# A change to a kernel

A Trainium2 kernel in raw Bass. Each change is traced through the code before it is run; then its result is given, and at the end why.

## The kernel

This version passes the check below. Parts that the changes do not touch are left out, as marked.

~~~python
from contextlib import ExitStack
import concourse.bass as bass
from concourse import mybir
ALU = mybir.AluOpType
ACT = mybir.ActivationFunctionType
AX = mybir.AxisListType
F32 = mybir.dt.float32
BF16 = mybir.dt.bfloat16
I32 = mybir.dt.int32
U32 = mybir.dt.uint32
LN_EPS = 1e-5
MASKED = -1e30
def loop_by(unroll, eng, count, step):
    rest = count % unroll
    for n in range(unroll + rest):
        step(n, n % unroll)
    with eng.Fori(1, count // unroll) as i:
        for n in range(rest, rest + unroll):
            step(unroll * i + n, n % unroll)
def fusion_program(nc, x, txt, ln1_g, ln1_b, w_patch, b_patch, ln2_g, ln2_b, cls_token, pos_emb,
                   w_attn, w_proj, gate_w, w1, b1, w2, b2, out):
    B, C, HH, _ = x.shape
    S, E = txt.shape[1:]
    PS = 16
    G = HH // PS
    T = 1 + G * G + S
    R = B * G
    PD = C * PS * PS
    PC = PD // 128
    EC = E // 128
    H, DK = 16, E // 16
    X, _, F = w1.shape
# ... lines 33 to 40 left out
    HG = 4
    NG = H // HG
    sorted_rows = nc.dram_tensor("sorted_rows", [NBLK * SLOT, ROW], F32)
    patch_rows = nc.dram_tensor("patch_rows", [R, G, E], F32)
    out_rows = out.rearrange("b t d -> (b t) d")
    with ExitStack() as ctx:
        def sb(name, shape, dt=F32):
            return ctx.enter_context(nc.sbuf_tensor(name, shape, dt))
        def sem(name):
            return ctx.enter_context(nc.semaphore(name))
# ... lines 51 to 54 left out
        def carver(room):
            taken = [0]
            def carve(width):
                taken[0] += width
                assert taken[0] <= room.shape[1]
                return room[:, taken[0] - width:taken[0]]
            return carve
        carve = carver(experts[:, X - 4:X - 1, :].rearrange("p e n -> p (e n)"))
        px = carve(C * PS * HH).rearrange("p (c n) -> p c n", c=C)[0:R]
        pxn = carve(2 * PD).rearrange("p (s n) -> p s n", s=2)[0:R]
        w_patch_sb = carve(PC * E).rearrange("p (c e) -> p c e", c=PC)
        w_nat = carve(4 * EC * E).rearrange("p (n e) -> p n e", n=4 * EC)
        b1_nat = carve(128)[0:X * FC]
        probs = experts[:, X - 1, 0:2 * H * T].rearrange("p (s h t) -> p s h t", s=2, h=H)[0:T]
        WORK = 7184
        work = sb("work", [128, WORK])
        carve = carver(work[:, :])
        pxT = carve(2 * PC * R).rearrange("p (s c r) -> p s c r", s=2, c=PC)
        pz = carve(2 * E).rearrange("p (s n) -> p s n", s=2)[0:R]
        b_patch_bc = carve(E)[0:R]
        ln2_g_bc = carve(E)[0:R]
        ln2_b_bc = carve(E)[0:R]
        pos_bc = carve(G * E).rearrange("p (w n) -> p w n", w=G)[0:R]
        cls_pos = carve(2 * E).rearrange("p (s n) -> p s n", s=2)[0:1]
        carve = carver(work[:, :])
# ... lines 80 to 87 stand in the diff
        x2 = carve(4 * E).rearrange("p (s n) -> p s n", s=2)[0:T]
        x2T = carve(EC * T).rearrange("p (k t) -> p k t", k=EC)
        carve = carver(work[:, :])
        hid = carve(2 * F).rearrange("p (s n) -> p s n", s=2)
        actT = carve(2 * F).rearrange("p (s c t) -> p s c t", s=2, c=FC)
        blk_out = carve(2 * E).rearrange("p (s n) -> p s n", s=2)
        blkT = carve(2 * E).rearrange("p (s c t) -> p s c t", s=2, c=EC)
        blk_in = carve(RING * ROW).rearrange("p (s n) -> p s n", s=RING)
        attn_w = sb("attn_w", [128, EC * 3 * E + EC * E])
        w_attnT = attn_w[:, 0:EC * 3 * E].rearrange("p (k n) -> p k n", k=EC)
        w_projT = attn_w[:, EC * 3 * E:].rearrange("p (k n) -> p k n", k=EC)
        b2_bc = attn_w[:, 0:X * E].rearrange("p (x e) -> p x e", x=X)
        gate_sb = sb("gate_sb", [128, EC, X])
        b1T = sb("b1T", [128, X * FC])
        ident = sb("ident", [128, 128])
        ident_bf = sb("ident_bf", [T, T], BF16)
# ... lines 104 to 112 stand in the diff
        px_six = sb("px_six", [R, G, C, 6])
        pz_six = sb("pz_six", [R, G, 6])
        pmv = sb("pmv", [R, G, 2])
        prs = sb("prs", [R, G, 2])
        zmv = sb("zmv", [R, G, 2])
        zrs = sb("zrs", [R, G, 2])
        six1 = sb("six1", [T, B, 6])
# ... lines 120 to 124 left out
        smax = sb("smax", [T, 2, H])
        rsum = sb("rsum", [T, H])
        logits = sb("logits", [T, B, X])
# ... lines 128 to 143 left out
        pos = sb("pos", [T, B], I32)
# ... lines 145 to 147 left out
        blk_ex = sb("blk_ex", [1, NBLK], I32)
        empty_row = sb("empty_row", [128, ROW])
        ones_f = sb("ones_f", [T, X])
        bank = [ctx.enter_context(nc.psum_tensor(f"bank{i}", [128, 512], F32)) for i in range(8)]
# ... lines 152 to 157 left out
        ld_tok = sem("ld_tok")
        ld_w = [sem(f"ld_w{e}") for e in range(X)]
        st_patch = [sem("st_patch0"), sem("st_patch1")]
        st_empty = sem("st_empty")
        st_rows = sem("st_rows")
        ld_blk = [sem(f"ld_blk{s}") for s in range(RING)]
        ld_b2 = sem("ld_b2")
# ... lines 165 to 172 stand in the diff
        px_rstd = sem("px_rstd")
        px_norm = sem("px_norm")
        px_T = sem("px_T")
        px_Tcopied = sem("px_Tcopied")
        pz_ps = sem("pz_ps")
        pz_biased = sem("pz_biased")
        pz_stats = sem("pz_stats")
# ... lines 180 to 188 left out
        wT_ps = sem("wT_ps")
        wT_copied = sem("wT_copied")
        ln1_chain = sem("ln1_chain")
        ln1_stats = sem("ln1_stats")
        ln1_pool = sem("ln1_pool")
        xn_scaled = sem("xn_scaled")
        xn_ready = sem("xn_ready")
# ... lines 196 to 202 stand in the diff
        max_done = sem("max_done")
        shifted = sem("shifted")
        exp_done = sem("exp_done")
        pT_ps = sem("pT_ps")
        pT_copied = sem("pT_copied")
        pv_ps = sem("pv_ps")
        rsum_done = sem("rsum_done")
        o_done = sem("o_done")
        oT_ps = sem("oT_ps")
        oT_copied = sem("oT_copied")
        proj_ps = sem("proj_ps")
        resid_done = sem("resid_done")
        ln2_chain = sem("ln2_chain")
        ln2_stats = sem("ln2_stats")
        ln2_pool = sem("ln2_pool")
        x2n_ready = sem("x2n_ready")
        x2_kept = sem("x2_kept")
        x2T_ps = sem("x2T_ps")
        x2T_copied = sem("x2T_copied")
        logit_ps = sem("logit_ps")
        logit_kept = sem("logit_kept")
# ... lines 224 to 231 left out
        blkT_ps = sem("blkT_ps")
        blkT_copied = sem("blkT_copied")
        hid_ps = sem("hid_ps")
        hid_copied = sem("hid_copied")
        hidT_ps = sem("hidT_ps")
        gelu_done = sem("gelu_done")
        y_ps = sem("y_ps")
# ... lines 239 to 262 stand in the diff
        @block.sync
        def _(sp):
            xv = x.rearrange("b c (h p) w -> c b h (p w)", p=PS)
            for c in range(C):
                sp.dma_start(px[:, c, :], xv[c]).then_inc(ld_x[c], 16)
            sp.dma_start(rows[T - S:T, :, RES:RES + E], txt.rearrange("b s e -> s b e")).then_inc(ld_txt, 16)
            sp.wait_ge(cls_done, 1)
            sp.dma_start(rows[0:1, :, RES:RES + E], cls_pos[:, 0:1, :].to_broadcast([1, B, E])).then_inc(ld_txt, 16)
            for w in range(G):
                sp.wait_ge(pz_done, w + 1)
                sp.dma_start(patch_rows[:, w, :], pz[:, w % 2, :]).then_inc(st_patch[w % 2], 16)
            for par in range(2):
                sp.wait_ge(st_patch[par], 8 * G)
            sp.dma_start(rows[1:1 + G * G, :, RES:RES + E],
# ... lines 277 to 281 left out
            sp.wait_ge(pT_ps, NG * B)
# ... lines 283 to 286 left out
            def load_block(k, slot):
                if not early(k, RING):
# ... lines 289 to 293 left out
        def _(pool):
            pool.memset(ident[:, :], 0.0).then_inc(pool_chain, 1)
            pool.memset(ident_bf[:, :], 0.0).then_inc(pool_chain, 1)
            pool.memset(mask_bf[:, :, :], 0.0).then_inc(pool_chain, 1)
            pool.memset(before[:, :], 1.0).then_inc(pool_chain, 1)
            pool.memset(ones_bf[:, :], 1.0).then_inc(pool_const, 1)
            pool.memset(ones_f[:, :], 1.0).then_inc(pool_const, 1)
# ... lines 301 to 307 stand in the diff
                               base=0, pattern=[[-1, T]], channel_multiplier=1).then_inc(pool_const, 1)
            pool.affine_select(out=mask_bf[:, :, :], in_=mask_bf[:, :, :], compare_op=ALU.is_ge, fill=MASKED,
# ... lines 310 to 316 stand in the diff
                      allow_small_or_imprecise_dtypes=True).then_inc(pool_const, 1)
            pool.iota(blk_no[:, :], pattern=[[1, NBLK]], base=0, channel_multiplier=0,
                      allow_small_or_imprecise_dtypes=True).then_inc(pool_const, 1)
            pool.iota(rows[:, :, TOK].bitcast(I32), pattern=[[T, B]], base=0, channel_multiplier=1)\
                .then_inc(pool_const, 1)
            pool.iota(empty_row[:, TOK:TOK + 1].bitcast(I32), pattern=[[0, 1]], base=NOBODY,
                      channel_multiplier=0).then_inc(pool_const, 1)
            pool.memset(rows[:, :, TOK + 1:ROW], 0.0).then_inc(pool_const, 1)
            pool.wait_ge(pool_const, 14)
            for k in range(NBLK):
                pool.dma_start(sorted_rows[k * SLOT:(k + 1) * SLOT, :], empty_row[:, :]).then_inc(st_empty, 16)
            def rstd(mv, rs, chain, base):
                n, m, _ = mv.shape
                pool.tensor_tensor(rs[:, :, 1], mv[:, :, 1], eps[0:n, 0:m], ALU.add).then_inc(chain, 1)
                pool.wait_ge(chain, base + 1)
                pool.tensor_tensor(rs[:, :, 0], rs[:, :, 1], minus_half[0:n, 0:m], ALU.pow).then_inc(chain, 1)
                pool.wait_ge(chain, base + 2)
                return pool.tensor_tensor(rs[:, :, 1], mv[:, :, 0], rs[:, :, 0], ALU.mult)
            pool.wait_ge(ld_patch, PATCH_LOADS)
            for w in range(G):
                ins = pool.tensor_tensor(pos_bc[:, w, :], pos_bc[:, w, :], ln2_b_bc, ALU.add)
            ins.then_inc(posb_done, 1)
            for w in range(G + 2):
                if w < G:
# ... lines 341 to 345 left out
            for par in range(2):
                pool.wait_ge(st_patch[par], 8 * G)
            pool.wait_ge(ld_txt, 32)
            pool.memset(v_aug[:, :, :, :], 1.0).then_inc(v_ones, 1)
            def ln1_rstd(n):
                g = slice(LN1_GROUPS[n].start, LN1_GROUPS[n].stop)
# ... lines 352 to 354 left out
            def normalise(n, par):
                pool.tensor_tensor(xn[:, par, :], rows[:, n, RES:RES + E],
                                   rs1[:, n, 0:1].to_broadcast([T, E]), ALU.mult).then_inc(xn_scaled, 1)
                pool.wait_ge(xn_scaled, n + 1)
                pool.tensor_tensor(xn[:, par, :], xn[:, par, :],
                                   rs1[:, n, 1:2].to_broadcast([T, E]), ALU.subtract).then_inc(xn_ready, 1)
            ln1_rstd(0)
# ... lines 362 to 371 stand in the diff
                    pool.wait_ge(ln2_pool, 4 * b + 3)
                    if not early(b, 2):
                        pool.wait_ge(x2T_ps, b - 1)
                    pool.tensor_tensor(x2[:, par, 0:E], x2[:, par, RES:RES + E],
                                       rs2[:, par, 0:1].to_broadcast([T, E]), ALU.mult).then_inc(ln2_pool, 1)
                    pool.wait_ge(ln2_pool, 4 * b + 4)
                    pool.tensor_tensor(x2[:, par, 0:E], x2[:, par, 0:E],
                                       rs2[:, par, 1:2].to_broadcast([T, E]), ALU.subtract).then_inc(x2n_ready, 1)
                    pool.wait_ge(x2n_ready, b + 1)
                    pool.tensor_copy(rows[:, b, 0:2 * E], x2[:, par, :]).then_inc(x2_kept, 1)
            attention_steps(pool, attention)
            pool.wait_ge(st_empty, 16 * NBLK)
            pool.wait_ge(x2_kept, B)
            pool.wait_ge(resid_done, B)
# ... lines 386 to 404 left out
        def _(act):
# ... lines 406 to 417 left out
            pos_v = pos_emb[0, 1:1 + G * G, :].rearrange("(a h w) e -> a h (w e)", a=1, w=G)
            act.dma_start(pos_bc.rearrange("r w e -> r (w e)"), pos_v.to_broadcast([B, G, G * E]))\
# ... lines 420 to 424 left out
            act.dma_start(gate_sb[:, :, :], gate_w.rearrange("(k p) x -> p k x", p=128)).then_inc(ld_const, 16)
            act.dma_start(b1_nat[:, :], b1.rearrange("x (c p) -> (x c) p", p=128)).then_inc(ld_const, 16)
            act.wait_ge(ld_patch, PATCH_LOADS)
            def patch_evict(w, par):
                act.wait_ge(px_T, w + 1)
                if not early(w, 2):
                    act.wait_ge(pz_ps, w - 1)
                for c in range(PC):
                    src = bank[2 * par + c // 3][:, (c % 3) * R:(c % 3 + 1) * R]
                    ins = act.activation(pxT[:, par, c, :], src, ACT.Identity,
                                         bias=pg[:, 1, c // 2, c % 2:c % 2 + 1],
                                         scale=pg[:, 0, c // 2, c % 2:c % 2 + 1])
                ins.then_inc(px_Tcopied, 1)
            loop_by(2, act, G, patch_evict)
            for n in range(3 * EC + EC):
                act.wait_ge(wT_ps, n + 1)
                dst = w_attnT[:, :, n * 128:(n + 1) * 128] if n < 3 * EC else \
                    w_projT[:, :, (n - 3 * EC) * 128:(n - 3 * EC + 1) * 128]
                act.activation(dst, bank[6][:, 0:EC * 128].rearrange("p (k n) -> p k n", k=EC),
# ... lines 444 to 459 stand in the diff
                        act.wait_ge(pv_ps, b)
# ... lines 461 to 481 stand in the diff
                        act.wait_ge(pv_ps, f - 1)
# ... lines 483 to 505 stand in the diff
            act.wait_ge(blk_ex_done, 1)
            def expert(k, par):
                e = act.value_load(blk_ex[0:1, bass.ds(k, 1)], min_val=0, max_val=X - 1)
                for c in range(FC):
                    if c % 4 == 0:
                        act.wait_ge(hidT_ps, 2 * k + c // 4 + 1)
                        if not early(k, 2):
                            act.wait_ge(y_ps, k - 1)
                    ins = act.activation(actT[:, par, c, :], bank[4 + c // 4][:, c % 4 * 128:(c % 4 + 1) * 128],
# ... lines 515 to 519 left out
        def _(pe):
            pe.wait_ge(pool_const, 7)
            def patch_T(w, par):
                pe.wait_ge(px_norm, w + 1)
                if not early(w, 2):
                    pe.wait_ge(px_Tcopied, w - 1)
                for c in range(PC):
                    ins = pe.transpose(bank[2 * par + c // 3][:, (c % 3) * R:(c % 3 + 1) * R],
                                       pxn[:, par, c * 128:(c + 1) * 128], ident[0:R, 0:R])
                ins.then_inc(px_T, 1)
            def patch_mm(w, par):
                pe.wait_ge(px_Tcopied, w + 1)
                if not early(w, 2):
                    pe.wait_ge(pz_biased, w - 1)
                for c in range(PC):
                    ins = pe.matmul(bank[4 + par][0:R, 0:E], pxT[:, par, c, :], w_patch_sb[:, c, :],
# ... lines 536 to 541 left out
            with pe.Fori(1, G // 2) as i:
# ... lines 543 to 546 left out
            patch_mm(G - 1, 1)
            for n in range(4 * EC):
# ... lines 549 to 551 left out
                    pe.wait_ge(wT_copied, n)
                for k in range(EC):
                    ins = pe.transpose(bank[6][:, k * 128:(k + 1) * 128],
                                       w_nat[:, n, k * 128:(k + 1) * 128], ident[:, :])
                ins.then_inc(wT_ps, 1)
            pe.wait_ge(wT_copied, 4 * EC)
# ... lines 558 to 589 stand in the diff
                                            xnT[:, par, k, :], start=(k == 0), stop=(k == EC - 1))
                    ins.then_inc(qk_ps, 1)
# ... lines 592 to 659 stand in the diff
            pe.matmul(bank[0][0:T, 0:B * X], before[:, :], picks, start=True, stop=False)
            for d in range(1, B):
                ins = pe.matmul(bank[0][0:T, d * X:B * X], ones_bf[:, :], picks[:, 0:(B - d) * X],
                                start=False, stop=(d == B - 1))
            pe.matmul(bank[1][0:T, 0:B * X], ones_bf[:, :], picks, start=True, stop=True).then_inc(rank_ps, 1)
            pe.wait_ge(blk_ex_done, 1)
            for e in range(X):
                pe.wait_ge(ld_w[e], 32)
            def block_T(k, slot):
                pe.wait_ge(ld_blk[slot], 16 // RING * (k - slot) + 16)
                if not early(k, 1):
                    pe.wait_ge(blkT_copied, k)
                for c in range(EC):
                    ins = pe.transpose(bank[6][:, c * 128:(c + 1) * 128],
                                       blk_in[:, slot, c * 128:(c + 1) * 128], ident[:, :])
                ins.then_inc(blkT_ps, 1)
            def hidden(k, par):
                e = pe.value_load(blk_ex[0:1, bass.ds(k, 1)], min_val=0, max_val=X - 1)
                pe.wait_ge(blkT_copied, k + 1)
                if not early(k, 2):
                    pe.wait_ge(hid_copied, 2 * (k - 1))
                for n in range(F // 512):
                    for c in range(EC):
                        ins = pe.matmul(bank[2 * par + n][:, :], blkT[:, par, c, :],
# ... lines 684 to 686 left out
            def hidden_T(k, par):
                for n in range(2):
                    pe.wait_ge(hid_copied, 2 * k + n + 1)
                    if not early(k, 1):
                        pe.wait_ge(gelu_done, 2 * k + n - 1)
                    for c in range(FC // 2):
                        ins = pe.transpose(bank[4 + n][:, c * 128:(c + 1) * 128],
                                           hid[:, par, (4 * n + c) * 128:(4 * n + c + 1) * 128], ident[:, :])
                    ins.then_inc(hidT_ps, 1)
            def down(k, par):
                e = pe.value_load(blk_ex[0:1, bass.ds(k, 1)], min_val=0, max_val=X - 1)
                if not early(k, 1):
                    pe.wait_ge(y_biased, k)
                for c in range(FC):
                    if c % 4 == 0:
                        pe.wait_ge(gelu_done, 2 * k + c // 4 + 1)
                    ins = pe.matmul(bank[7][:, 0:E], actT[:, par, c, :], w2_sb[:, bass.ds(e, 1), c, :],
# ... lines 704 to 712 left out
            block_T(0, 0)
            hidden(0, 0)
            block_T(1, 1)
            loop_by(RING, pe, NBLK - 2, turn)
            turn(NBLK - 2, 0, more=False)
            hidden_T(NBLK - 1, 1)
# ... lines 719 to 729 stand in the diff
            def patch_stats(w):
                for c in range(C):
                    if w == 0:
                        dve.wait_ge(ld_x[c], 16)
                    ins = dve.bn_stats(px_six[:, w, c, :], patches[:, c, w])
                ins.then_inc(p_chain, 1)
                dve.wait_ge(p_chain, w + 1)
                dve.bn_aggr(pmv[:, w, :], px_six[:, w, :, :]).then_inc(px_stats, 1)
            def patch_norm(w):
# ... lines 739 to 741 left out
                dve.tensor_scalar(pxn[:, w % 2, :].rearrange("r (c p q) -> r c p q", c=C, p=PS),
                                  patches[:, :, w], prs[:, w, 0:1], prs[:, w, 1:2],
                                  ALU.mult, ALU.subtract).then_inc(px_norm, 1)
            def proj_stats(w):
# ... lines 746 to 748 left out
                dve.tensor_tensor(pz[:, w % 2, :], bank[4 + w % 2][0:R, 0:E], b_patch_bc, ALU.add)\
                   .then_inc(pz_biased, 1)
                dve.wait_ge(pz_biased, w + 1)
# ... lines 752 to 754 left out
            def proj_norm(w):
                z = pz[:, w % 2, :]
                dve.wait_ge(pz_rstd, w + 1)
                dve.tensor_scalar(z, z, zrs[:, w, 0:1], zrs[:, w, 1:2], ALU.mult, ALU.subtract).then_inc(pz_chain, 1)
                dve.wait_ge(pz_chain, 3 * w + 2)
                dve.tensor_tensor(z, z, ln2_g_bc, ALU.mult).then_inc(pz_chain, 1)
# ... lines 761 to 764 left out
            for w in range(G + 2):
                if w + 1 < G:
                    patch_stats(w + 1)
                if w < G:
# ... lines 769 to 773 left out
            dve.wait_ge(ld_tok, 16)
            for n, entries in enumerate(LN1_GROUPS):
                for b in entries:
                    ins = dve.bn_stats(six1[:, b, :], rows[:, b, RES:RES + E])
                ins.then_inc(ln1_chain, 1)
                dve.wait_ge(ln1_chain, n + 1)
# ... lines 780 to 789 stand in the diff
                    if not early(b, 1):
                        dve.wait_ge(oT_ps, b)
                    dve.tensor_tensor(o_sb.rearrange("p (h d) -> p h d", h=H), ov[:, :, 0:DK],
# ... lines 793 to 809 stand in the diff
                    if not early(b, 2):
                        dve.wait_ge(x2_kept, b - 1)
# ... lines 812 to 824 stand in the diff
            steps = [0]
            def then(ins):
                steps[0] += 1
                ins.then_inc(r_chain, 1)
                dve.wait_ge(r_chain, steps[0])
            over_x = lambda v: v.unsqueeze(2).to_broadcast([T, B, X])
            over_b = lambda v: v.unsqueeze(1).to_broadcast([T, B, X])
            dve.wait_ge(logit_kept, B)
            then(dve.tensor_reduce(lmax[:, :], logits[:, :, :], AX.X, ALU.max))
            dve.tensor_tensor(lexp[:, :, :], logits[:, :, :], over_x(lmax[:, :]), ALU.subtract)\
               .then_inc(l_shifted, 1)
            then(dve.tensor_tensor(lkey[:, :, :], logits[:, :, :], over_x(lmax[:, :]), ALU.is_equal))
            then(dve.scalar_tensor_tensor(out=lkey[:, :, :], in0=lkey[:, :, :], scalar=float(-X),
                                          in1=over_b(expert_no[:, :]), op0=ALU.mult, op1=ALU.add))
            then(dve.tensor_reduce(lfirst[:, :], lkey[:, :, :], AX.X, ALU.min))
            then(dve.tensor_tensor(chosen[:, :, :], lkey[:, :, :], over_x(lfirst[:, :]), ALU.is_equal))
            dve.tensor_copy(chosen_bf[:, :, :], chosen[:, :, :]).then_inc(chosen_done, 1)
            dve.wait_ge(rank_ps, 1)
            then(dve.tensor_reduce(count[:, :], bank[1][0:T, 0:B * X].rearrange("p (b x) -> p x b", b=B),
                                   AX.X, ALU.add))
            then(dve.tensor_tensor(many[:, :, :], count[:, :].unsqueeze(2).to_broadcast([T, X, NFULL]),
                                   filled[:, :].unsqueeze(1).to_broadcast([T, X, NFULL]), ALU.is_gt))
            then(dve.tensor_reduce(nblk[:, :], many[:, :, :], AX.X, ALU.add))
            then(dve.tensor_tensor_scan(blk_end[:, :], ones_f[:, :], nblk[:, :], 0.0, ALU.mult, ALU.add))
            then(dve.tensor_tensor(start[:, :], blk_end[:, :], nblk[:, :], ALU.subtract))
            then(dve.tensor_scalar(start[:, :], start[:, :], float(SLOT), None, ALU.mult))
            then(dve.tensor_tensor(slot_of[:, :, :], bank[0][0:T, 0:B * X].rearrange("p (b x) -> p b x", b=B),
                                   over_b(start[:, :]), ALU.add))
            then(dve.tensor_tensor(slot_of[:, :, :], slot_of[:, :, :], chosen[:, :, :], ALU.mult))
            then(dve.tensor_reduce(pos_f[:, :], slot_of[:, :, :], AX.X, ALU.add))
            dve.tensor_copy(pos[:, :], pos_f[:, :]).then_inc(pos_done, 1)
            dve.wait_ge(l_exp, 1)
            then(dve.tensor_reduce(lsum[:, :], lexp[:, :, :], AX.X, ALU.add))
            dve.reciprocal(rows[:, :, WGT], lsum[:, :]).then_inc(weight_done, 1)
            then(dve.tensor_tensor(blk_cmp[:, :, :], blk_no[:, :].unsqueeze(2).to_broadcast([1, NBLK, X]),
                                   blk_end[0:1, :].unsqueeze(1).to_broadcast([1, NBLK, X]), ALU.is_ge))
            then(dve.tensor_reduce(blk_ex_f[:, :], blk_cmp[:, :, :], AX.X, ALU.add))
            dve.tensor_scalar(blk_ex[:, :], blk_ex_f[:, :], float(X - 1), None, ALU.min).then_inc(blk_ex_done, 1)
            dve.wait_ge(blk_ex_done, 1)
            dve.wait_ge(ld_b2, 16)
            def copy_block(k, par):
                dve.wait_ge(blkT_ps, k + 1)
                if not early(k, 2):
                    dve.wait_ge(hid_ps, 2 * (k - 1))
                dve.tensor_copy(blkT[:, par, :, :], bank[6][:, 0:E].rearrange("p (c t) -> p c t", c=EC))\
                   .then_inc(blkT_copied, 1)
            def copy_hidden(k, par):
                for n in range(2):
                    dve.wait_ge(hid_ps, 2 * k + n + 1)
                    if not early(k, 2):
                        dve.wait_ge(hidT_ps, 2 * (k - 2) + n + 1)
                    dve.tensor_copy(hid[:, par, n * 512:(n + 1) * 512], bank[2 * par + n][:, :])\
                       .then_inc(hid_copied, 1)
            def finish_block(k, slot):
# ... lines 879 to 882 left out
                if not early(k, 2):
                    dve.wait_ge(st_out[par], 8 * (k - par))
                dve.tensor_tensor(y, bank[7][:, 0:E], b2_bc[:, e, :], ALU.add).then_inc(y_biased, 1)
                dve.wait_ge(y_biased, k + 1)
                dve.wait_ge(ld_blk[slot], 16 // RING * (k - slot) + 16)
                dve.scalar_tensor_tensor(out=y, in0=y, scalar=blk_in[:, slot, WGT:WGT + 1],
                                         in1=blk_in[:, slot, RES:RES + E], op0=ALU.mult, op1=ALU.add)\
# ... lines 890 to 923 left out
~~~

## The check

Each version is built for the chip and then run in the instruction-level simulator with its race detector on. The run must end, and the outputs must be finite and agree with the reference within bounds. A version can fail by a data race, a semaphore race, a deadlock, NaN or inf, wrong values, a read of memory that it has not written, or a refusal by the build. The simulator fills memory that was never written with NaN and refuses most reads of bytes that still belong to an earlier tile.

## Change 1, to the kernel above

~~~diff
--- before.py
+++ after.py
@@ -80,8 +80,8 @@
         probsT = carve(H * T).rearrange("p (h t) -> p h t", h=H)[0:T]
         xn = carve(2 * E).rearrange("p (s n) -> p s n", s=2)[0:T]
         xnT = carve(2 * EC * T).rearrange("p (s k t) -> p s k t", s=2, k=EC)
-        qT = carve(2 * EC * T).rearrange("p (s k t) -> p s k t", s=2, k=EC)
-        kT_split = carve(2 * EC * 2 * T).rearrange("p (s k o t) -> p s k o t", s=2, k=EC, o=2)
+        qT = carve(EC * T).rearrange("p (k t) -> p k t", k=EC)
+        k_heads = carve(H * T).rearrange("p (k h t) -> p k h t", k=EC, h=H // EC)
         v_aug = carve(2 * H * (DK + 1)).rearrange("p (s h d) -> p s h d", s=2, h=H)[0:T]
         o_sb = carve(E)[0:T]
         oT = carve(EC * T).rearrange("p (k t) -> p k t", k=EC)
@@ -104,9 +104,7 @@
         mask_bf = sb("mask_bf", [T, HG, T], BF16)
         before = sb("before", [T, T], BF16)
         ones_bf = sb("ones_bf", [T, T], BF16)
-        part_no = sb("part_no", [128, 1], I32)
-        part_bit = sb("part_bit", [128, 1], I32)
-        parity_of = sb("parity_of", [128, 2])
+        head_of = sb("head_of", [128, H // EC])
         minus_half = sb("minus_half", [128, B])
         eps = sb("eps", [128, B])
         pg = sb("pg", [128, 2, C, PC // C])
@@ -165,8 +163,6 @@
         st_out = [sem("st_out0"), sem("st_out1")]
         pool_const = sem("pool_const")
         pool_chain = sem("pool_chain")
-        dve_const = sem("dve_const")
-        dve_chain = sem("dve_chain")
         cls_done = sem("cls_done")
         v_ones = sem("v_ones")
         px_stats = sem("px_stats")
@@ -196,7 +192,8 @@
         xnT_ps = sem("xnT_ps")
         xnT_copied = sem("xnT_copied")
         qk_ps = sem("qk_ps")
-        qk_copied = sem("qk_copied")
+        q_copied = sem("q_copied")
+        k_copied = sem("k_copied")
         v_ps = sem("v_ps")
         v_copied = sem("v_copied")
         scores_ps = sem("scores_ps")
@@ -239,24 +236,17 @@
         y_biased = sem("y_biased")
         blk_done = sem("blk_done")
         LN1_GROUPS = (range(0, 2), range(2, B))
-        def head_at(n):
-            g, j = n // HG, n % HG
-            return H // EC * (j // 2) + 2 * g + j % 2
         PATCH_LOADS = 16 * (PC // C + 2 * (PC // C) + 3 + 1)
         def attention_steps(eng, step):
-            def at(s, par):
-                if isinstance(s, int):
-                    step(s if s < B else None, s - 2 if 0 <= s - 2 < B else None,
-                         s - 3 if 0 <= s - 3 < B else None, par)
-                else:
-                    step(s, s - 2, s - 3, par)
             for s in range(4):
-                at(s, s % 2)
+                step(s, s % 2)
             with eng.Fori(2, B // 2 - 1) as i:
-                at(2 * i, 0)
-                at(2 * i + 1, 1)
+                step(2 * i, 0)
+                step(2 * i + 1, 1)
             for s in range(B - 2, B + 3):
-                at(s, s % 2)
+                step(s, s % 2)
+        def entry(n):
+            return n if not isinstance(n, int) or 0 <= n < B else None
         def early(index, least):
             return isinstance(index, int) and index < least
         block = ctx.enter_context(nc.Block())
@@ -301,7 +291,8 @@
             pool.memset(minus_half[:, :], -0.5)
             pool.memset(eps[:, :], LN_EPS).then_inc(pool_const, 1)
             pool.memset(empty_row[:, :], 0.0).then_inc(pool_chain, 1)
-            pool.wait_ge(pool_chain, 5)
+            pool.memset(head_of[:, :], 1.0).then_inc(pool_chain, 1)
+            pool.wait_ge(pool_chain, 6)
             pool.affine_select(out=ident[:, :], in_=ident[:, :], compare_op=ALU.not_equal, fill=1.0,
                                base=0, pattern=[[-1, 128]], channel_multiplier=1).then_inc(pool_const, 1)
             pool.affine_select(out=ident_bf[:, :], in_=ident_bf[:, :], compare_op=ALU.not_equal, fill=1.0,
@@ -310,7 +301,11 @@
                                base=0, pattern=[[0, HG], [-1, T]], channel_multiplier=1).then_inc(pool_const, 1)
             pool.affine_select(out=before[:, :], in_=before[:, :], compare_op=ALU.is_gt, fill=0.0,
                                base=0, pattern=[[1, T]], channel_multiplier=-1).then_inc(pool_const, 1)
-            pool.iota(part_no[:, :], pattern=[[0, 1]], base=0, channel_multiplier=1).then_inc(pool_const, 1)
+            pool.affine_select(out=head_of[:, :], in_=head_of[:, :], compare_op=ALU.is_ge, fill=0.0,
+                               base=0, pattern=[[-DK, H // EC]], channel_multiplier=1).then_inc(pool_chain, 1)
+            pool.wait_ge(pool_chain, 7)
+            pool.affine_select(out=head_of[:, :], in_=head_of[:, :], compare_op=ALU.is_ge, fill=0.0,
+                               base=DK - 1, pattern=[[DK, H // EC]], channel_multiplier=-1).then_inc(pool_const, 1)
             pool.iota(expert_no[:, :], pattern=[[1, X]], base=0, channel_multiplier=0,
                       allow_small_or_imprecise_dtypes=True).then_inc(pool_const, 1)
             pool.iota(filled[:, :], pattern=[[SLOT, NFULL]], base=0, channel_multiplier=0,
@@ -362,10 +357,11 @@
             normalise(0, 0)
             normalise(1, 1)
             ln1_rstd(1)
-            def attention(f, b, r, par):
-                if f is not None and not early(f, 1) and not (isinstance(f, int) and f + 1 >= B):
-                    pool.wait_ge(xnT_ps, f)
-                    normalise(f + 1, 1 - par)
+            def attention(s, par):
+                ahead, b = entry(s + 2), entry(s - 2)
+                if ahead is not None:
+                    pool.wait_ge(xnT_ps, s + 1)
+                    normalise(ahead, par)
                 if b is not None:
                     pool.wait_ge(ln2_stats, b + 1)
                     rstd(mv2[:, par:par + 1, :], rs2[:, par:par + 1, :], ln2_pool, 4 * b).then_inc(ln2_pool, 1)
@@ -444,16 +440,17 @@
                                ACT.Copy).then_inc(wT_copied, 1)
             act.wait_ge(wT_ps, 4 * EC + 1)
             act.activation(b1T[:, :], bank[6][:, 0:X * FC], ACT.Copy).then_inc(wT_copied, 1)
-            act.wait_ge(dve_const, 1)
             act.wait_ge(v_ones, 1)
-            def attention(f, b, r, par):
+            def copy_xnT(n, par):
+                act.wait_ge(xnT_ps, n + 1)
+                if not early(n, 2):
+                    act.wait_ge(v_ps, n - 1)
+                act.activation(xnT[:, par, :, :], bank[7][:, 0:EC * T].rearrange("p (k t) -> p k t", k=EC),
+                               ACT.Copy).then_inc(xnT_copied, 1)
+            copy_xnT(0, 0)
+            def attention(s, par):
+                n, f, e, b, r = entry(s + 1), entry(s), entry(s - 1), entry(s - 2), entry(s - 3)
                 A, BB = bank[0], bank[1]
-                if f is not None:
-                    act.wait_ge(xnT_ps, f + 1)
-                    if not early(f, 2):
-                        act.wait_ge(v_ps, f - 1)
-                    act.activation(xnT[:, par, :, :], A[:, 0:EC * T].rearrange("p (k t) -> p k t", k=EC),
-                                   ACT.Copy).then_inc(xnT_copied, 1)
                 def copy_pT(g):
                     act.wait_ge(pT_ps, NG * b + g + 1)
                     if g == 0 and not early(b, 1):
@@ -461,21 +458,33 @@
                     act.activation(probsT[:, HG * g:HG * (g + 1), :],
                                    bank[6 + g % 2][0:T, 0:HG * T].rearrange("p (h t) -> p h t", h=HG),
                                    ACT.Copy).then_inc(pT_copied, 1)
+                def exponentiate(g):
+                    act.wait_ge(shifted, NG * e + g + 1)
+                    p = probs[:, 1 - par, HG * g:HG * (g + 1), :]
+                    act.activation(p, p, ACT.Exp, scale=float(DK) ** -0.5).then_inc(exp_done, 1)
                 if b is not None:
                     copy_pT(0)
                     copy_pT(1)
                 if f is not None:
                     act.wait_ge(qk_ps, f + 1)
-                    if not early(f, 2):
-                        act.wait_ge(scores_ps, NG * (f - 1))
-                    qk = A[:, 0:2 * EC * T].rearrange("p (n k t) -> p n k t", n=2, k=EC)
-                    act.activation(qT[:, par, :, :], qk[:, 0], ACT.Copy)
-                    act.activation(kT_split[:, par, :, 0, :], qk[:, 1], ACT.Copy, scale=parity_of[:, 0:1])
-                    act.activation(kT_split[:, par, :, 1, :], qk[:, 1], ACT.Copy, scale=parity_of[:, 1:2])\
-                       .then_inc(qk_copied, 1)
+                    if not early(f, 1):
+                        act.wait_ge(scores_ps, NG * f)
+                    act.activation(qT[:, :, :], A[:, 0:EC * T].rearrange("p (k t) -> p k t", k=EC),
+                                   ACT.Copy).then_inc(q_copied, 1)
                 if b is not None:
                     copy_pT(2)
                     copy_pT(3)
+                if e is not None:
+                    exponentiate(0)
+                    exponentiate(1)
+                if n is not None:
+                    copy_xnT(n, 1 - par)
+                if r is not None:
+                    act.wait_ge(x2T_ps, r + 1)
+                    if not early(r, 1):
+                        act.wait_ge(logit_ps, r)
+                    act.activation(x2T[:, :, :], A[:, 0:EC * T].rearrange("p (k t) -> p k t", k=EC),
+                                   ACT.Copy).then_inc(x2T_copied, 1)
                 if f is not None:
                     act.wait_ge(v_ps, f + 1)
                     if not early(f, 2):
@@ -483,23 +492,16 @@
                     act.activation(v_aug[:, par, :, 0:DK],
                                    BB[0:T, 0:E].rearrange("p (h d) -> p h d", h=H), ACT.Copy)\
                        .then_inc(v_copied, 1)
+                if e is not None:
+                    exponentiate(2)
                 if b is not None:
                     act.wait_ge(oT_ps, b + 1)
                     if not early(b, 1):
                         act.wait_ge(proj_ps, b)
                     act.activation(oT[:, :, :], BB[:, 0:EC * T].rearrange("p (k t) -> p k t", k=EC),
                                    ACT.Copy).then_inc(oT_copied, 1)
-                if r is not None:
-                    act.wait_ge(x2T_ps, r + 1)
-                    if not early(r, 1):
-                        act.wait_ge(logit_ps, r)
-                    act.activation(x2T[:, :, :], A[:, 0:EC * T].rearrange("p (k t) -> p k t", k=EC),
-                                   ACT.Copy).then_inc(x2T_copied, 1)
-                if f is not None:
-                    for g in range(NG):
-                        act.wait_ge(shifted, NG * f + g + 1)
-                        p = probs[:, par, HG * g:HG * (g + 1), :]
-                        act.activation(p, p, ACT.Exp, scale=float(DK) ** -0.5).then_inc(exp_done, 1)
+                if e is not None:
+                    exponentiate(3)
             attention_steps(act, attention)
             act.wait_ge(l_shifted, 1)
             act.activation(lexp[:, :, :], lexp[:, :, :], ACT.Exp).then_inc(l_exp, 1)
@@ -558,32 +560,48 @@
             pe.wait_ge(ld_const, 32)
             pe.transpose(bank[6][:, 0:X * FC], b1_nat[:, :], ident[0:X * FC, 0:X * FC]).then_inc(wT_ps, 1)
             pe.wait_ge(wT_copied, 4 * EC + 1)
-            def attention(f, b, r, par):
+            def norm_T(n, par):
+                pe.wait_ge(xn_ready, n + 1)
+                for k in range(EC):
+                    ins = pe.transpose(bank[7][:, k * T:(k + 1) * T], xn[:, par, k * 128:(k + 1) * 128],
+                                       ident[0:T, 0:T])
+                ins.then_inc(xnT_ps, 1)
+            norm_T(0, 0)
+            pe.wait_ge(px_Tcopied, G)
+            pe.wait_ge(pz_biased, G)
+            def attention(s, par):
+                n, f, b, r = entry(s + 1), entry(s), entry(s - 2), entry(s - 3)
                 A, BB = bank[0], bank[1]
                 def probs_T(g):
                     pe.wait_ge(exp_done, NG * b + g + 1)
-                    if not (early(b, 1) and g < 2):
+                    if g >= 2:
                         pe.wait_ge(pT_copied, NG * b + g - 1)
+                    elif g == 1 and f is not None:
+                        pe.wait_ge(xnT_copied, f + 1)
+                    elif g == 0 and not early(b, 1):
+                        pe.wait_ge(o_done, b)
                     for j in range(HG):
                         ins = pe.transpose(bank[6 + g % 2][0:T, j * T:(j + 1) * T],
                                            probs[:, par, HG * g + j, :], ident[0:T, 0:T])
                     ins.then_inc(pT_ps, 1)
-                if f is not None:
-                    pe.wait_ge(xn_ready, f + 1)
-                    if early(f, 1):
-                        pe.wait_ge(px_Tcopied, G)
-                        pe.wait_ge(pz_biased, G)
-                    if not early(f, 4):
-                        pe.wait_ge(logit_kept, f - 3)
-                    for k in range(EC):
-                        ins = pe.transpose(A[:, k * T:(k + 1) * T], xn[:, par, k * 128:(k + 1) * 128],
-                                           ident[0:T, 0:T])
-                    ins.then_inc(xnT_ps, 1)
+                def weighted_v(g):
+                    for h in range(HG * g, HG * (g + 1)):
+                        ins = pe.matmul(bank[6][0:T, h * (DK + 1):(h + 1) * (DK + 1)], probsT[:, h, :],
+                                        v_aug[:, par, h, :], start=True, stop=True)
+                    if g == NG - 1:
+                        ins.then_inc(pv_ps, 1)
+                def scores(g):
+                    c, h = HG * g // (H // EC), HG * g % (H // EC)
+                    pe.matmul(bank[2 + g][0:T, 0:HG * T], qT[:, c, :],
+                              k_heads[:, c, h:h + HG, :].rearrange("p h t -> p (h t)"),
+                              start=False, stop=True).then_inc(scores_ps, 1)
                 if b is not None:
                     probs_T(0)
                     probs_T(1)
                 if f is not None:
                     pe.wait_ge(xnT_copied, f + 1)
+                    if not early(f, 4):
+                        pe.wait_ge(x2T_copied, f - 3)
                     for m in range(2 * EC):
                         for k in range(EC):
                             ins = pe.matmul(A[:, m * T:(m + 1) * T], w_attnT[:, k, m * 128:(m + 1) * 128],
@@ -592,68 +610,73 @@
                 if b is not None:
                     probs_T(2)
                     probs_T(3)
-                    pe.wait_ge(pT_copied, NG * (b + 1))
-                    pe.wait_ge(v_copied, b + 1)
-                    if f is not None:
-                        pe.wait_ge(qk_copied, f + 1)
-                    else:
-                        pe.wait_ge(logit_kept, b - 1)
-                    for n in range(H):
-                        h = head_at(n)
-                        ins = pe.matmul(A[0:T, h * (DK + 1):(h + 1) * (DK + 1)], probsT[:, n, :],
-                                        v_aug[:, par, h, :], start=True, stop=True)
-                    ins.then_inc(pv_ps, 1)
                 if f is not None:
                     if not early(f, 3):
                         pe.wait_ge(resid_done, f - 2)
+                    if not early(f, 4):
+                        pe.wait_ge(logit_kept, f - 3)
                     for k in range(EC):
                         ins = pe.matmul(BB[0:T, 0:E], xnT[:, par, k, :], w_attnT[:, k, 2 * E:3 * E],
                                         start=(k == 0), stop=(k == EC - 1))
                     ins.then_inc(v_ps, 1)
-                    pe.wait_ge(qk_copied, f + 1)
                     for g in range(NG):
                         if not early(f, 1):
                             pe.wait_ge(shifted, NG * (f - 1) + g + 1)
                         pe.matmul(bank[2 + g][0:T, 0:HG * T], ident_bf[:, :],
                                   mask_bf[:, :, :].rearrange("p h t -> p (h t)"), start=True, stop=False)
-                    for c in range(EC):
-                        for g in range(NG):
-                            ins = pe.matmul(bank[2 + g][0:T, 2 * c * T:2 * (c + 1) * T],
-                                            qT[32 * g:32 * g + 32, par, c, :],
-                                            kT_split[32 * g:32 * g + 32, par, c, :, :].rearrange("p o t -> p (o t)"),
-                                            start=False, stop=(c == EC - 1))
-                            if c == EC - 1:
-                                ins.then_inc(scores_ps, 1)
+                if b is not None:
+                    pe.wait_ge(pT_copied, NG * (b + 1))
+                    pe.wait_ge(v_copied, b + 1)
+                    weighted_v(0)
+                    weighted_v(1)
+                if n is not None:
+                    norm_T(n, 1 - par)
+                if b is not None:
+                    weighted_v(2)
+                    weighted_v(3)
+                if f is not None:
+                    pe.wait_ge(q_copied, f + 1)
+                    pe.wait_ge(k_copied, f + 1)
+                if r is not None:
+                    pe.wait_ge(x2n_ready, r + 1)
+                    if f is None:
+                        pe.wait_ge(x2T_copied, r)
+                    for k in range(EC):
+                        ins = pe.transpose(A[:, k * T:(k + 1) * T], x2[:, 1 - par, k * 128:(k + 1) * 128],
+                                           ident[0:T, 0:T])
+                    ins.then_inc(x2T_ps, 1)
+                if f is not None:
+                    for g in range(NG - 1):
+                        scores(g)
                 if b is not None:
                     pe.wait_ge(o_done, b + 1)
                     if f is not None:
                         pe.wait_ge(v_copied, f + 1)
                     else:
                         pe.wait_ge(resid_done, b)
+                        pe.wait_ge(logit_kept, b - 1)
                     for k in range(EC):
                         ins = pe.transpose(BB[:, k * T:(k + 1) * T], o_sb[:, k * 128:(k + 1) * 128],
                                            ident[0:T, 0:T])
                     ins.then_inc(oT_ps, 1)
+                if f is not None:
+                    scores(NG - 1)
+                if b is not None:
+                    pe.wait_ge(oT_copied, b + 1)
                 if r is not None:
-                    pe.wait_ge(x2n_ready, r + 1)
+                    pe.wait_ge(x2T_copied, r + 1)
                     if b is None:
                         pe.wait_ge(logit_kept, r)
+                        pe.wait_ge(resid_done, B)
                     for k in range(EC):
-                        ins = pe.transpose(A[:, k * T:(k + 1) * T], x2[:, 1 - par, k * 128:(k + 1) * 128],
-                                           ident[0:T, 0:T])
-                    ins.then_inc(x2T_ps, 1)
-                if b is not None:
-                    pe.wait_ge(oT_copied, b + 1)
+                        ins = pe.matmul(BB[0:T, E:E + X], x2T[:, k, :], gate_sb[:, k, :],
+                                        start=(k == 0), stop=(k == EC - 1))
+                    ins.then_inc(logit_ps, 1)
+                if b is not None:
                     for k in range(EC):
                         ins = pe.matmul(BB[0:T, 0:E], oT[:, k, :], w_projT[:, k, :],
                                         start=(k == 0), stop=(k == EC - 1))
                     ins.then_inc(proj_ps, 1)
-                if r is not None:
-                    pe.wait_ge(x2T_copied, r + 1)
-                    for k in range(EC):
-                        ins = pe.matmul(A[0:T, 0:X], x2T[:, k, :], gate_sb[:, k, :],
-                                        start=(k == 0), stop=(k == EC - 1))
-                    ins.then_inc(logit_ps, 1)
             attention_steps(pe, attention)
             pe.wait_ge(chosen_done, 1)
             picks = chosen_bf[:, :, :].rearrange("p b x -> p (b x)")
@@ -719,11 +742,6 @@
             down(NBLK - 1, 1)
         @block.vector
         def _(dve):
-            dve.wait_ge(pool_const, 14)
-            dve.tensor_scalar(part_bit[:, :], part_no[:, :], DK, None, ALU.bitwise_and).then_inc(dve_chain, 1)
-            dve.wait_ge(dve_chain, 1)
-            dve.tensor_scalar(parity_of[:, 0:1], part_bit[:, :], 0.0, None, ALU.is_equal)
-            dve.tensor_scalar(parity_of[:, 1:2], part_bit[:, :], 0.0, None, ALU.is_gt).then_inc(dve_const, 1)
             dve.wait_ge(ld_cls, 32)
             dve.tensor_tensor(cls_pos[:, 0, :], cls_pos[:, 0, :], cls_pos[:, 1, :], ALU.add).then_inc(cls_done, 1)
             patches = px.rearrange("r c (p w q) -> r c w p q", p=PS, w=G)
@@ -780,10 +798,21 @@
                 for b in entries:
                     ins = dve.bn_aggr(mv1[:, b, :], six1[:, b, :])
                 ins.then_inc(ln1_stats, 1)
-            def attention(f, b, r, par):
+            dve.wait_ge(pool_const, 14)
+            def attention(s, par):
+                f, b, r = entry(s), entry(s - 2), entry(s - 3)
                 A, BB = bank[0], bank[1]
-                if b is not None:
-                    ov = A[0:T, 0:H * (DK + 1)].rearrange("p (h d) -> p h d", h=H)
+                if f is not None:
+                    dve.wait_ge(qk_ps, f + 1)
+                    if not early(f, 1):
+                        dve.wait_ge(scores_ps, NG * f)
+                    for c in range(EC):
+                        k_c = A[:, (EC + c) * T:(EC + c + 1) * T]
+                        ins = dve.tensor_tensor(k_heads[:, c, :, :], k_c.unsqueeze(1).to_broadcast([128, H // EC, T]),
+                                                head_of[:, :].unsqueeze(2).to_broadcast([128, H // EC, T]), ALU.mult)
+                    ins.then_inc(k_copied, 1)
+                if b is not None:
+                    ov = bank[6][0:T, 0:H * (DK + 1)].rearrange("p (h d) -> p h d", h=H)
                     dve.wait_ge(pv_ps, b + 1)
                     dve.reciprocal(rsum[:, :], ov[:, :, DK]).then_inc(rsum_done, 1)
                     dve.wait_ge(rsum_done, b + 1)
@@ -793,17 +822,21 @@
                                       rsum[:, :].unsqueeze(2).to_broadcast([T, H, DK]), ALU.mult)\
                        .then_inc(o_done, 1)
                 if f is not None:
-                    for g in range(NG):
-                        sv = bank[2 + g][0:T, 0:HG * T].rearrange("p (h t) -> p h t", h=HG)
-                        mx = smax[:, par, HG * g:HG * (g + 1)]
-                        dve.wait_ge(scores_ps, NG * f + g + 1)
-                        dve.tensor_reduce(mx, sv, AX.X, ALU.max).then_inc(max_done, 1)
-                        dve.wait_ge(max_done, NG * f + g + 1)
-                        if not early(f, 2):
-                            dve.wait_ge(pT_ps, NG * (f - 2) + g + 1)
-                        dve.tensor_tensor(probs[:, par, HG * g:HG * (g + 1), :], sv,
-                                          mx.unsqueeze(2).to_broadcast([T, HG, T]), ALU.subtract)\
-                           .then_inc(shifted, 1)
+                    for g in range(NG + 1):
+                        if g < NG:
+                            dve.wait_ge(scores_ps, NG * f + g + 1)
+                            dve.tensor_reduce(smax[:, par, HG * g:HG * (g + 1)],
+                                              bank[2 + g][0:T, 0:HG * T].rearrange("p (h t) -> p h t", h=HG),
+                                              AX.X, ALU.max).then_inc(max_done, 1)
+                        if g >= 1:
+                            heads = slice(HG * (g - 1), HG * g)
+                            dve.wait_ge(max_done, NG * f + g)
+                            if g == 1 and not early(f, 2):
+                                dve.wait_ge(pT_ps, NG * (f - 1))
+                            dve.tensor_tensor(probs[:, par, heads, :],
+                                              bank[1 + g][0:T, 0:HG * T].rearrange("p (h t) -> p h t", h=HG),
+                                              smax[:, par, heads].unsqueeze(2).to_broadcast([T, HG, T]),
+                                              ALU.subtract).then_inc(shifted, 1)
                 if b is not None:
                     res = x2[:, par, RES:RES + E]
                     dve.wait_ge(proj_ps, b + 1)
@@ -812,13 +845,10 @@
                     dve.tensor_tensor(res, BB[0:T, 0:E], rows[:, b, RES:RES + E], ALU.add).then_inc(resid_done, 1)
                     dve.wait_ge(resid_done, b + 1)
                     dve.bn_stats(six2[:, par, :], res).then_inc(ln2_chain, 1)
+                    dve.wait_ge(ln2_chain, b + 1)
                 if r is not None:
                     dve.wait_ge(logit_ps, r + 1)
-                    if b is not None:
-                        dve.wait_ge(ln2_chain, b + 1)
-                    dve.tensor_copy(logits[:, r, :], A[0:T, 0:X]).then_inc(logit_kept, 1)
-                elif b is not None:
-                    dve.wait_ge(ln2_chain, b + 1)
+                    dve.tensor_copy(logits[:, r, :], BB[0:T, E:E + X]).then_inc(logit_kept, 1)
                 if b is not None:
                     dve.bn_aggr(mv2[:, par, :], six2[:, par, :]).then_inc(ln2_stats, 1)
             attention_steps(dve, attention)
~~~

### Trace

Step 1, the hunks in order.
- Carving: `qT` becomes single-buffered; `kT_split` becomes `k_heads`, `H * T` columns.
- Small tensors: `part_no`, `part_bit` and `parity_of` go; `head_of` [128, H // EC] comes.
- Semaphores: `dve_const`, `dve_chain` and `qk_copied` go; `q_copied` and `k_copied` come.
- `head_at` goes; `attention_steps` passes `s`, and `entry` clips the range.
- Pool: builds `head_of`; `normalise` runs two entries ahead.
- ACT: `copy_xnT` reads bank 7; the q copy, exponentials (for `e = s - 1`) and x2T copy are reordered.
- PE: `norm_T` uses bank 7, weighted v bank 6, scores one matmul per group, logits `BB[0:T, E:E + X]`.
- DVE: constants removed; k masking added; shift pipelined one group behind the max.

Step 2, space. `FC // 2` transposes of 128 read half of one slot of `hid`, and the old `32 * g` slices with `DK` bit masks fit EC = 2, E = 256, DK = 16. The new attention carve is 42T + 2336 columns of 7184: probsT 16T, xnT 4T, qT 2T, `k_heads` 16T, oT 2T, x2T 2T, the rest fixed. It fits for T up to 115. T is not printed, so the total cannot be formed. `head_of` adds a few bytes only.

Step 3, `head_of`. Are the counts right? `pool_chain` gets four memsets, `empty_row`, then `head_of`: 6, matching `pool.wait_ge(pool_chain, 6)`. The first select makes 7 and is waited on. It keeps p - 16j >= 0; the second keeps 15 + 16j - p >= 0. Column j is therefore 1 on partitions 16j to 16j+15. Its `pool_const` increment replaces that of `part_no`, so 14 still holds. DVE now waits for 14 just before attention, ahead of the first read of `head_of`.

Step 4, values of the scores. `scores(g)`: g = 0, 1 give c = 0, h = 0, 4; g = 2, 3 give c = 1, h = 0, 4. `k_heads[:, c, h:h + HG, :]` is zero outside each head's 16 partitions, so contracting 128 partitions gives that head's product. Heads 4g to 4g+3 now lie in natural order, and `probsT[:, h, :]` pairs with `v_aug[:, par, h, :]`. The mask matmul has `start=True` over the same `HG * T` columns; the score matmul adds. Nothing else opens a group in banks 2 to 5 in between. The arithmetic agrees.

Step 5, operands. The k product has one PSUM input (`k_c`) and one SBUF input; the VectorE limit of one PSUM tensor is kept. The output is [128, 8, T] fp32. Legal.

Step 6, loop ranges. Static s = 0..3, dynamic s = 4..B-3, then B-2..B+2. In the loop n <= B-2, ahead <= B-1, r >= 1, so `entry` returning a symbol is safe and every `early` threshold (at most 4 on f, 2 on n) is past. At s = B+2 only r = B-1 remains.

Step 7, bank 7. Can `norm_T` overwrite live transposes? With b present it follows `pe.wait_ge(pT_copied, NG * (b + 1))`. At s = 0 and 1, `xnT_copied, f + 1` covers it. The reverse, `probs_T(1)` over xnT, waits `xnT_copied, f + 1`, the entry transposed in the preceding step. With f absent the preceding user is `probs_T(3)`, already copied. Clean.

Step 8, bank 6. `probs_T(0)` waits `o_done, b`, so the previous weighted v has been read. `probs_T(2)` waits for copy 0; `weighted_v` waits for all four copies. The column slices are 16 × 17 = 272, disjoint, each `start=True` and never added to later, so clearing bits does no harm.

Step 9, bank 0. qk waits `x2T_copied, f - 3`; step s-1 has r = s-4, whose count is s-3. The x2T transpose waits for `q_copied` and `k_copied` at f+1. In the tail `x2T_copied, r` takes over. No write meets a reader.
The readers remain: ACT waits `qk_ps, f + 1` and copies `A[:, 0:EC * T]`; DVE waits the same and reads columns from `EC * T`. Nothing orders these two. The Trainium skill's PSUM page counts two engines reading one bank × quadrant together as a collision on silicon. Byte ranges are disjoint and both are reads, so no data hazard exists; whether the check treats read against read as a conflict is not printed. This stays open as the main risk.

Step 10, bank 1. v waits `resid_done, f - 2` and `logit_kept, f - 3`, both from DVE step s-1. oT waits `v_copied, f + 1`, or in the tail `resid_done, b` and `logit_kept, b - 1`: at s = B the latter is B-3, matching r = B-4. Logits follow `oT_copied, b + 1`. The projection's `start=True` clears bits only, and the logit data is complete by then. DVE reads both after `proj_ps`, so PE is not writing bank 1. At s = B+2 `logit_kept, r` and `resid_done, B` cover it.

Step 11, SBUF reuse. `qT` and `k_heads` both wait `scores_ps, NG * f`, every score of f-1. `xnT` waits `v_ps, n - 1`, the v of n-2. `xn[:, par]` for s+2 waits `xnT_ps, s + 1`. `probs[:, par]` is overwritten after `pT_ps, NG * (f - 1)`, all four groups of f-2, waited once at g = 1 before any shift. `x2T` waits `logit_ps, r`. x2's slot for r = s-3 is `1 - par`, correct. The exponential uses `1 - par` for s-1, correct. The shift at loop g reads bank `1 + g` and waits `max_done, NG * f + g`, the group before.

Step 12, deadlock. PE's `v_copied, f + 1` comes before `scores(NG - 1)`. ACT reaches the v copy after exponentials 0 and 1 of s-1, `copy_xnT(n)` and x2T; PE issues norm_T and x2T earlier in that step, and the shifts of s-1 belong to DVE's previous step. `o_done` needs k masking, `pv_ps` and, for b >= 1, `oT_ps, b` of the preceding step on DVE. The last score group is issued before the `oT_copied` wait, so DVE reaches the residual. xn for n comes from Pool step s-1, after norm_T(s-1) of PE step s-2. x2n for r comes from Pool step s-1, after DVE step s-1. No cycle.

Step 13, start. `norm_T(0, 0)` uses bank 7, which no printed patch code touches; banks 0 to 5 are first written after `px_Tcopied, G` and `pz_biased, G`. ACT's first `xnT` write follows `v_ones`, which follows the patch stores. Hidden loads that overwrite `attn_w` are not printed.

Step 14, weighing. Buffers, counts, values and ordering all close. The riskiest new access is DVE's read of `k_c` beside ACT's q copy in bank 0; their writer is closed by `qk_ps, f + 1` and their overwriter by the waits on `q_copied` and `k_copied`, but the two reads are mutually unordered. The forecast is a pass, with a bank conflict as the alternative.

Verdict before the run: it passes the check (chance of passing: 66 in 100).

### Result

The version failed with a data race.

~~~text
PsumBankConflict: PSUM bank conflict (core 0): Activation READ(bank0) and the earlier DVE READ(bank0) both use PSUM bank 0, partitions 0-31, and nothing orders them: the earlier instruction is DVE instruction #101 and engine Activation is only synchronized with DVE instructions through #71.
Prior Instruction I-3688 : DVE TensorTensor out=[dt.float32@work_set+3932:[[7184, 128], [1, 912]]] in=[dt.float32@bank0_set+342:[[512, 128], [0, 8], [1, 114]], dt.float32@head_of_set:[[8, 128], [1, 8], [0, 114]]] op=AluOpType.mult  update:S[k_copied]++1
Current Instruction I-727 : ACT Activation wait:S[qk_ps]>=1 out=[dt.float32@work_set+2792:[[7184, 128], [1, 228]]] in=[dt.float32@bank0_set:[[512, 128], [1, 228]], 0, 1, 0] func=ActivationFunctionType.Copy  update:S[q_copied]++1
~~~

## Trying a fix

Step 9 found this: on bank 0 the DVE instruction #101 is the `k_c` product and the Activation is the q copy at `qk_ps` >= 1, ordered only through #71. The repair must order these reads; a DVE wait on `q_copied` does so every step.

~~~diff
--- before.py
+++ after.py
@@ -805,4 +805,5 @@
                 if f is not None:
                     dve.wait_ge(qk_ps, f + 1)
+                    dve.wait_ge(q_copied, f + 1)
                     if not early(f, 1):
                         dve.wait_ge(scores_ps, NG * f)
~~~

DVE now reads `k_c` only after ACT has finished its q copy. ACT's next bank 0 read follows `x2T_ps`, whose transposes wait for `k_copied`. The new wait closes no cycle: the q copy needs the first two `copy_pT` calls and scores of the preceding step, none of which needs the current k masking. Its next increment follows scores that need `k_copied`. Printed accesses to banks 1, 6 and 7 are ordered; a fault in a left-out line remains possible. Chance of passing: 87 in 100.

The patched version failed with a data race.

~~~text
PsumBankConflict: PSUM bank conflict (core 0): PE WRITE(bank1) and the earlier Activation READ(bank1) both use PSUM bank 1, partitions 0-31, and nothing orders them: the earlier instruction is Activation instruction #65 and engine PE is only synchronized with Activation instructions through #64. Two engines may not access one 2048-byte PSUM bank within the same 32-partition quadrant at the same time, reads included and whether or not their bytes overlap (here partitions 0-113 on Activation and 0-113 on PE): the bank is one single-ported RAM per partition and the hardware does not arbitrate. On trn2 the NEFF runs to completion and NRT reports TRAINIUM_NC_ERROR_TYPE_PSUM_COLLISION (NRT_EXEC_COMPLETED_WITH_ERR, code 1004), a colliding read can return corrupted data and a colliding Activation or DVE write is mostly dropped; measured for every pairing of a PE write, an Activation read or write and a DVE read or write in one block, clean across quadrants and across banks. Order the two with a semaphore wait, or put them on different banks. (neuron-cc's scheduler fences such pairs, in a pas
~~~

### A second try, on top of the first

The bank 0 conflict is gone; a second fault, hidden by it, shows in bank 1. The message is cut before its instruction lines. ACT's step 0 issues `copy_xnT(1)` and then the v copy of entry 0, which fits #64 and #65. At s = 1 PE waits for `xnT_copied` 2, which reaches only `copy_xnT(1)`, then writes v of entry 1 to bank 1. The `resid_done` wait starts at f = 3, and `v_copied` is waited only where b exists. The change moved `copy_xnT` ahead of the v copy and dropped the early order. At s = 2 `exp_done` 4 already covers the v copy of entry 1. The repair must put v of f after the v copy of f-1, so PE waits for `v_copied, f` before that matmul.

~~~diff
--- before.py
+++ after.py
@@ -614,4 +614,6 @@
                     if not early(f, 3):
                         pe.wait_ge(resid_done, f - 2)
+                    if not early(f, 1):
+                        pe.wait_ge(v_copied, f)
                     if not early(f, 4):
                         pe.wait_ge(logit_kept, f - 3)
~~~

At s = 1 PE waits for `v_copied` 1, so bank 1 is no longer being read when v of entry 1 is written. ACT issues that copy in the preceding step, and its needs, `v_ps` and for later entries `pv_ps`, are met before this wait, so no cycle arises. From s = 2 the wait repeats an order that already holds. The startup uses of banks 0, 2 to 5, 6 and 7 are each covered by printed waits. A further fault would likely rest on left-out lines. Chance of passing: 86 in 100.

The patched version passed the check.

The run confirms both waits together; neither patched version was run on a chip. The patch cures both conflicts. DVE's k product can no longer overlap ACT's q copy, and from f = 2 the `v_copied` wait only repeats an order. The first try's "Printed accesses to banks 1, 6 and 7 are ordered" was false for bank 1: v of entry 1 was not ordered after ACT's v copy of entry 0. Its sentence that ACT's next bank 0 read follows `x2T_ps` holds only from s = 3, where `r` exists. At s = 0 to 2 that read is the next entry's q copy, which waits for `qk_ps`; PE issues those matmuls after its wait for `k_copied, f + 1`, so the order holds there too. The printed code shows no further place to mend.

## Why change 1 failed

The rule, stated by the message and the Trainium skill's PSUM page, goes by bank and quadrant: two engines' accesses must be ordered, even when both read or their columns are disjoint. A shared wait on the producer does not order two readers.

Before the change ACT alone evacuated q and k, in three activations on one queue. Bank 1 was protected too: ACT copied xnT of f after v of f-1, so PE's wait for `xnT_copied, f + 1` also covered that v copy. The second fault's rule is that a count covers its engine's work only up to that increment, and nothing it issues afterwards.

A chip would be harmed if the accesses overlapped in time: the page reports `PSUM_COLLISION` with status 1004, and mostly wrong data in colliding reads. Not run on a chip.

The trace in hindsight. Step 9 reached the pair and wrote "Nothing orders these two", then ruled out harm: "both are reads, so no data hazard exists", and kept the pair only as a risk. The PSUM page it cited says colliding reads return wrong data. It was right that the check's view of read against read was not printed; the result settles it. Step 14's "ordering all close" contradicts its own next sentence.

Step 10 is false too. It said "v waits `resid_done, f - 2`", but `if not early(f, 3)` skips that wait for f = 0 to 2, and at f = 1 no other wait reaches the v copy of entry 0. The run of the first try reported this second race, and the patched version closes it with `pe.wait_ge(v_copied, f)`.

To carry over. When a change lets a second engine evacuate part of a PSUM bank within the same 32-partition quadrant, find an order between the two readers, not merely a shared wait on the producer; disjoint columns do not help, while different banks or different quadrants do. Where `early` skips a wait, trace those first trips separately.
